# Re-timing of the embedding gathers, the split between TensorE and VectorE transposes, and the choice of pre-added quad rounds in a DLRM tower kernel

A Trainium2 kernel in raw Bass, reviewed for correctness before it was run.

## The reference

~~~python
import numpy as np
import jax
import jax.numpy as jnp
def _softmax(x, axis=-1):
    return jax.nn.softmax(x, axis=axis)
def _gelu(x):
    return jax.nn.gelu(x, approximate=True)
def _silu(x):
    return jax.nn.silu(x)
def _sigmoid(x):
    return jax.nn.sigmoid(x)
def _layernorm(x, axis=-1, eps=1e-05):
    m = jnp.mean(x, axis=axis, keepdims=True)
    v = jnp.var(x, axis=axis, keepdims=True)
    return (x - m) / jnp.sqrt(v + eps)
def _scatter_add(tgt, idx, src, axis=0):
    return tgt.at[idx].add(src)
def _segment_sum(src, seg, n):
    return jax.ops.segment_sum(src, seg, n)
kernel_name = 'mk_dlrm_tower_d1_rec_r8_2623c5'
def setup_inputs(seed: int=0):
    np.random.seed(seed)
    _w = jnp.asarray
    def _rec_inputs():
        import jax
        import jax.numpy as jnp
        _tk = jax.random.key(seed)
        dense_ctx = jax.random.normal(jax.random.fold_in(_tk, 190), (512, 16), jnp.float32)
        ids = jnp.stack([jax.random.randint(jax.random.fold_in(_tk, 200 + f), (512,), 0, v, jnp.int32) for f, v in enumerate([125000, 12500, 1000, 1000, 1000, 125000, 1250, 12500, 1250, 12500, 12500, 125000, 1000, 12500, 1250, 12500, 1250, 1000, 1250, 1250, 1250, 1250, 1250, 1250, 1000, 1250, 12500, 1000, 1000, 1000, 1250, 1250, 1000, 1000, 1000, 1000, 1000, 1000, 1250, 1250])], axis=1)
        tbl_0 = 0.05 * jax.random.normal(jax.random.fold_in(_tk, 500 + 0), (125000, 64), jnp.float32)
        tbl_1 = 0.05 * jax.random.normal(jax.random.fold_in(_tk, 500 + 1), (12500, 64), jnp.float32)
        tbl_2 = 0.05 * jax.random.normal(jax.random.fold_in(_tk, 500 + 2), (1000, 64), jnp.float32)
        tbl_3 = 0.05 * jax.random.normal(jax.random.fold_in(_tk, 500 + 3), (1000, 64), jnp.float32)
        tbl_4 = 0.05 * jax.random.normal(jax.random.fold_in(_tk, 500 + 4), (1000, 64), jnp.float32)
        tbl_5 = 0.05 * jax.random.normal(jax.random.fold_in(_tk, 500 + 5), (125000, 64), jnp.float32)
        tbl_6 = 0.05 * jax.random.normal(jax.random.fold_in(_tk, 500 + 6), (1250, 64), jnp.float32)
        tbl_7 = 0.05 * jax.random.normal(jax.random.fold_in(_tk, 500 + 7), (12500, 64), jnp.float32)
        tbl_8 = 0.05 * jax.random.normal(jax.random.fold_in(_tk, 500 + 8), (1250, 64), jnp.float32)
        tbl_9 = 0.05 * jax.random.normal(jax.random.fold_in(_tk, 500 + 9), (12500, 64), jnp.float32)
        tbl_10 = 0.05 * jax.random.normal(jax.random.fold_in(_tk, 500 + 10), (12500, 64), jnp.float32)
        tbl_11 = 0.05 * jax.random.normal(jax.random.fold_in(_tk, 500 + 11), (125000, 64), jnp.float32)
        tbl_12 = 0.05 * jax.random.normal(jax.random.fold_in(_tk, 500 + 12), (1000, 64), jnp.float32)
        tbl_13 = 0.05 * jax.random.normal(jax.random.fold_in(_tk, 500 + 13), (12500, 64), jnp.float32)
        tbl_14 = 0.05 * jax.random.normal(jax.random.fold_in(_tk, 500 + 14), (1250, 64), jnp.float32)
        tbl_15 = 0.05 * jax.random.normal(jax.random.fold_in(_tk, 500 + 15), (12500, 64), jnp.float32)
        tbl_16 = 0.05 * jax.random.normal(jax.random.fold_in(_tk, 500 + 16), (1250, 64), jnp.float32)
        tbl_17 = 0.05 * jax.random.normal(jax.random.fold_in(_tk, 500 + 17), (1000, 64), jnp.float32)
        tbl_18 = 0.05 * jax.random.normal(jax.random.fold_in(_tk, 500 + 18), (1250, 64), jnp.float32)
        tbl_19 = 0.05 * jax.random.normal(jax.random.fold_in(_tk, 500 + 19), (1250, 64), jnp.float32)
        tbl_20 = 0.05 * jax.random.normal(jax.random.fold_in(_tk, 500 + 20), (1250, 64), jnp.float32)
        tbl_21 = 0.05 * jax.random.normal(jax.random.fold_in(_tk, 500 + 21), (1250, 64), jnp.float32)
        tbl_22 = 0.05 * jax.random.normal(jax.random.fold_in(_tk, 500 + 22), (1250, 64), jnp.float32)
        tbl_23 = 0.05 * jax.random.normal(jax.random.fold_in(_tk, 500 + 23), (1250, 64), jnp.float32)
        tbl_24 = 0.05 * jax.random.normal(jax.random.fold_in(_tk, 500 + 24), (1000, 64), jnp.float32)
        tbl_25 = 0.05 * jax.random.normal(jax.random.fold_in(_tk, 500 + 25), (1250, 64), jnp.float32)
        tbl_26 = 0.05 * jax.random.normal(jax.random.fold_in(_tk, 500 + 26), (12500, 64), jnp.float32)
        tbl_27 = 0.05 * jax.random.normal(jax.random.fold_in(_tk, 500 + 27), (1000, 64), jnp.float32)
        tbl_28 = 0.05 * jax.random.normal(jax.random.fold_in(_tk, 500 + 28), (1000, 64), jnp.float32)
        tbl_29 = 0.05 * jax.random.normal(jax.random.fold_in(_tk, 500 + 29), (1000, 64), jnp.float32)
        tbl_30 = 0.05 * jax.random.normal(jax.random.fold_in(_tk, 500 + 30), (1250, 64), jnp.float32)
        tbl_31 = 0.05 * jax.random.normal(jax.random.fold_in(_tk, 500 + 31), (1250, 64), jnp.float32)
        tbl_32 = 0.05 * jax.random.normal(jax.random.fold_in(_tk, 500 + 32), (1000, 64), jnp.float32)
        tbl_33 = 0.05 * jax.random.normal(jax.random.fold_in(_tk, 500 + 33), (1000, 64), jnp.float32)
        tbl_34 = 0.05 * jax.random.normal(jax.random.fold_in(_tk, 500 + 34), (1000, 64), jnp.float32)
        tbl_35 = 0.05 * jax.random.normal(jax.random.fold_in(_tk, 500 + 35), (1000, 64), jnp.float32)
        tbl_36 = 0.05 * jax.random.normal(jax.random.fold_in(_tk, 500 + 36), (1000, 64), jnp.float32)
        tbl_37 = 0.05 * jax.random.normal(jax.random.fold_in(_tk, 500 + 37), (1000, 64), jnp.float32)
        tbl_38 = 0.05 * jax.random.normal(jax.random.fold_in(_tk, 500 + 38), (1250, 64), jnp.float32)
        tbl_39 = 0.05 * jax.random.normal(jax.random.fold_in(_tk, 500 + 39), (1250, 64), jnp.float32)
        _rk = jax.random.fold_in(_tk, 7)
        W_top1 = 0.0354441 * jax.random.normal(jax.random.fold_in(_tk, 801), (796, 512), jnp.float32)
        W_top2 = 0.0441942 * jax.random.normal(jax.random.fold_in(_tk, 802), (512, 256), jnp.float32)
        W_top3 = 0.0625 * jax.random.normal(jax.random.fold_in(_tk, 803), (256, 1), jnp.float32)
        b_top1 = jnp.zeros((512,), jnp.float32)
        b_top2 = jnp.zeros((256,), jnp.float32)
        return (dense_ctx, ids, tbl_0, tbl_1, tbl_2, tbl_3, tbl_4, tbl_5, tbl_6, tbl_7, tbl_8, tbl_9, tbl_10, tbl_11, tbl_12, tbl_13, tbl_14, tbl_15, tbl_16, tbl_17, tbl_18, tbl_19, tbl_20, tbl_21, tbl_22, tbl_23, tbl_24, tbl_25, tbl_26, tbl_27, tbl_28, tbl_29, tbl_30, tbl_31, tbl_32, tbl_33, tbl_34, tbl_35, tbl_36, tbl_37, tbl_38, tbl_39, W_top1, b_top1, W_top2, b_top2, W_top3)
    dense_ctx, ids, tbl_0, tbl_1, tbl_2, tbl_3, tbl_4, tbl_5, tbl_6, tbl_7, tbl_8, tbl_9, tbl_10, tbl_11, tbl_12, tbl_13, tbl_14, tbl_15, tbl_16, tbl_17, tbl_18, tbl_19, tbl_20, tbl_21, tbl_22, tbl_23, tbl_24, tbl_25, tbl_26, tbl_27, tbl_28, tbl_29, tbl_30, tbl_31, tbl_32, tbl_33, tbl_34, tbl_35, tbl_36, tbl_37, tbl_38, tbl_39, W_top1, b_top1, W_top2, b_top2, W_top3 = _rec_inputs()
    def _L0_rec_setup():
        import jax, jax.numpy as jnp
        import numpy as np
        def _pair_indices(num_fields):
            i_idx, j_idx = np.triu_indices(num_fields, k=1)
            return (jnp.asarray(i_idx), jnp.asarray(j_idx))
        key = jax.random.key(seed)
        k1, k2 = jax.random.split(key)
        B, F, D = (256, 40, 64)
        P = F * (F - 1) // 2
        x = jax.random.normal(k1, (B, F, D), dtype=jnp.float32)
        W = jax.random.normal(k2, (P, D, D), dtype=jnp.float32) * (1.0 / np.sqrt(D))
        return {'x': x, 'W': W}
    _L0_rec_all = _L0_rec_setup()
    _L0_rec_in = {k: v for k, v in _L0_rec_all.items() if k in ('W',)}
    del _L0_rec_all
    return {'dense_ctx': dense_ctx, 'ids': ids, 'tbl_0': tbl_0, 'tbl_1': tbl_1, 'tbl_2': tbl_2, 'tbl_3': tbl_3, 'tbl_4': tbl_4, 'tbl_5': tbl_5, 'tbl_6': tbl_6, 'tbl_7': tbl_7, 'tbl_8': tbl_8, 'tbl_9': tbl_9, 'tbl_10': tbl_10, 'tbl_11': tbl_11, 'tbl_12': tbl_12, 'tbl_13': tbl_13, 'tbl_14': tbl_14, 'tbl_15': tbl_15, 'tbl_16': tbl_16, 'tbl_17': tbl_17, 'tbl_18': tbl_18, 'tbl_19': tbl_19, 'tbl_20': tbl_20, 'tbl_21': tbl_21, 'tbl_22': tbl_22, 'tbl_23': tbl_23, 'tbl_24': tbl_24, 'tbl_25': tbl_25, 'tbl_26': tbl_26, 'tbl_27': tbl_27, 'tbl_28': tbl_28, 'tbl_29': tbl_29, 'tbl_30': tbl_30, 'tbl_31': tbl_31, 'tbl_32': tbl_32, 'tbl_33': tbl_33, 'tbl_34': tbl_34, 'tbl_35': tbl_35, 'tbl_36': tbl_36, 'tbl_37': tbl_37, 'tbl_38': tbl_38, 'tbl_39': tbl_39, 'W_top1': W_top1, 'b_top1': b_top1, 'W_top2': W_top2, 'b_top2': b_top2, 'W_top3': W_top3, 'L0_rec_W': _L0_rec_in['W']}
def reference(dense_ctx, ids, tbl_0, tbl_1, tbl_2, tbl_3, tbl_4, tbl_5, tbl_6, tbl_7, tbl_8, tbl_9, tbl_10, tbl_11, tbl_12, tbl_13, tbl_14, tbl_15, tbl_16, tbl_17, tbl_18, tbl_19, tbl_20, tbl_21, tbl_22, tbl_23, tbl_24, tbl_25, tbl_26, tbl_27, tbl_28, tbl_29, tbl_30, tbl_31, tbl_32, tbl_33, tbl_34, tbl_35, tbl_36, tbl_37, tbl_38, tbl_39, W_top1, b_top1, W_top2, b_top2, W_top3, L0_rec_W):
    import jax
    import jax.numpy as jnp
    def _L0_rec_ref(x, W):
        import jax, jax.numpy as jnp
        import numpy as np
        def _pair_indices(num_fields):
            i_idx, j_idx = np.triu_indices(num_fields, k=1)
            return (jnp.asarray(i_idx), jnp.asarray(j_idx))
        B, F, D = x.shape
        i_idx, j_idx = _pair_indices(F)
        vi = x[:, i_idx, :]
        vj = x[:, j_idx, :]
        viW = jnp.einsum('bpd,pde->bpe', vi, W)
        out = jnp.einsum('bpe,bpe->bp', viW, vj)
        return out
    e = jnp.stack([tbl_0[ids[:, 0]], tbl_1[ids[:, 1]], tbl_2[ids[:, 2]], tbl_3[ids[:, 3]], tbl_4[ids[:, 4]], tbl_5[ids[:, 5]], tbl_6[ids[:, 6]], tbl_7[ids[:, 7]], tbl_8[ids[:, 8]], tbl_9[ids[:, 9]], tbl_10[ids[:, 10]], tbl_11[ids[:, 11]], tbl_12[ids[:, 12]], tbl_13[ids[:, 13]], tbl_14[ids[:, 14]], tbl_15[ids[:, 15]], tbl_16[ids[:, 16]], tbl_17[ids[:, 17]], tbl_18[ids[:, 18]], tbl_19[ids[:, 19]], tbl_20[ids[:, 20]], tbl_21[ids[:, 21]], tbl_22[ids[:, 22]], tbl_23[ids[:, 23]], tbl_24[ids[:, 24]], tbl_25[ids[:, 25]], tbl_26[ids[:, 26]], tbl_27[ids[:, 27]], tbl_28[ids[:, 28]], tbl_29[ids[:, 29]], tbl_30[ids[:, 30]], tbl_31[ids[:, 31]], tbl_32[ids[:, 32]], tbl_33[ids[:, 33]], tbl_34[ids[:, 34]], tbl_35[ids[:, 35]], tbl_36[ids[:, 36]], tbl_37[ids[:, 37]], tbl_38[ids[:, 38]], tbl_39[ids[:, 39]]], axis=1)
    z = _L0_rec_ref(e, L0_rec_W)
    z = z.reshape(z.shape[0], -1)
    h = jnp.concatenate([z, dense_ctx], axis=1)
    h = jnp.maximum(h @ W_top1 + b_top1, 0.0)
    h = jnp.maximum(h @ W_top2 + b_top2, 0.0)
    y = h @ W_top3
    return y
_drawn_inputs = setup_inputs
def setup_inputs(seed=0):
    import zlib
    import numpy as np
    out = dict(_drawn_inputs(seed))
    spreads = {'b_top1': (0.0, 0.1), 'b_top2': (0.0, 0.1)}
    factors = {}
    for name, (base, spread) in spreads.items():
        noise = np.random.default_rng([zlib.crc32(name.encode()), seed]).standard_normal(out[name].shape)
        drawn = base * np.exp(spread * noise) if base else spread * noise
        out[name] = jnp.asarray(drawn.astype(out[name].dtype))
    for name, factor in factors.items():
        out[name] = (out[name] * factor).astype(out[name].dtype)
    return out
~~~

## The kernel before

This version passed the check below.

~~~python
from contextlib import ExitStack
import concourse.bass as bass
from concourse import mybir
F32 = mybir.dt.float32
I32 = mybir.dt.int32
I16 = mybir.dt.int16
BF16 = mybir.dt.bfloat16
ALU = mybir.AluOpType
ACT = mybir.ActivationFunctionType
ROWS = 128
BANK = 512
FIELDS = 40
DIM = 64
BATCH = 512
DENSE = 16
CHUNKS = BATCH // ROWS
UNITS = FIELDS // 2
QUAD = 32
ROUND = 4
DUO_SLOTS = 3
PROD_ROUNDS = 4
PROD_SLOTS = PROD_ROUNDS * ROUND
LAG = 2
GATHER_SLOTS = 6
W_SLOTS = 8
PAIRED = 14
QUADS = (UNITS - PAIRED) // 2
BLOCK_ROUNDS = QUAD // 4
GATHER_LEAD = 2
FOLD_LEAD = 6
FOLDED = range(9, 20)
INSIDE = 3
GATHERED_FIRST = 16
ROUND_GATHERS = [4] * 24
LATE_GATHERS = [1, 1, 2, 1, 1, 3, 1, 2, 1, 2, 1]
UNADDED = [29]
def pair_index(i, j):
    return i * FIELDS - i * (i + 1) // 2 + (j - i - 1)
HOT_FIELDS = [2, 3, 4, 12, 17, 24, 27, 28]
HOT_UNITS = len(HOT_FIELDS) // 2
LANES = 128
WARM_UP = 8
PARTS = 3
FIELD_ORDER = HOT_FIELDS + [f for f in range(FIELDS) if f not in HOT_FIELDS]
def fields_of(u):
    return FIELD_ORDER[2 * u], FIELD_ORDER[2 * u + 1]
class Plan:
    def __init__(self):
        pairs = []
        for u in range(PAIRED):
            pairs += [("pair", k, u) for k in range(u - u % 2)]
            if u % 4 == 3:
                pairs += self.mixed(u)
        full = len(pairs) // ROUND
        self.rounds = [pairs[i * ROUND:(i + 1) * ROUND] for i in range(full)]
        self.quad_start = []
        inside = pairs[full * ROUND:]
        for c in range(QUADS):
            u = PAIRED + 2 * c
            self.quad_start.append(len(self.rounds))
            if u % 4 == 2:
                inside += self.mixed(u + 1)
            if len(inside) == ROUND:
                self.rounds.append(inside)
                inside = []
            for k in range(0, u, 2):
                self.rounds.append([("low", k, c), ("low", k + 1, c), ("high", k, c), ("high", k + 1, c)])
        if inside:
            self.rounds.append(inside)
        assert all(len(r) == ROUND for r in self.rounds[:-1])
        self.duos = [d for r in self.rounds for d in r]
        self.blocks = -(-len(self.rounds) // BLOCK_ROUNDS)
        assert len(self.rounds) == BLOCK_ROUNDS * (self.blocks - 1) + 1 and ROUND * 4 + DENSE == QUAD
        self.gather_times()
        self.added = [r for r in range(self.quad_start[0], len(self.rounds)) if self.is_quad(r) and r not in UNADDED]
    def gather_times(self):
        parts = 2 * CHUNKS
        after = [0] * GATHERED_FIRST
        for r, count in enumerate(ROUND_GATHERS + LATE_GATHERS):
            after += [max(ROUND * r - 1, 1)] * count
        assert len(ROUND_GATHERS) == self.quad_start[0] + 1 and len(after) == parts * (UNITS - HOT_UNITS)
        self.gather_after = after
        for u in range(HOT_UNITS + GATHERED_FIRST // parts, UNITS):
            assert after[parts * (u + 1 - HOT_UNITS) - 1] + GATHER_LEAD <= self.transposed_at(u)
        for u in range(PAIRED, UNITS):
            assert self.transposed_at(u) // ROUND + 2 <= self.quad_start[(u - PAIRED) // 2]
    def mixed(self, u):
        return [(f"mix{n}", u - 3, u) for n in range(3)]
    def by_pe(self, u):
        return len([v for v in range(HOT_UNITS, u + 1) if v not in FOLDED])
    def is_quad(self, r):
        return self.rounds[r][0][0] == "low"
    def first_round(self, u):
        if u >= PAIRED:
            return self.quad_start[(u - PAIRED) // 2]
        return next(d for d, duo in enumerate(self.duos) if u in duo[1:]) // ROUND
    def transposed_at(self, u):
        if u <= HOT_UNITS:
            return 0
        if u >= FOLDED.start:
            gathered = self.gather_after[2 * CHUNKS * (u + 1 - HOT_UNITS) - 1] + FOLD_LEAD
            if u < FOLDED.start + INSIDE:
                return gathered
            return max(ROUND * -(-gathered // ROUND), self.transposed_at(u - 1) // ROUND * ROUND + ROUND)
        return next(d for d, duo in enumerate(self.duos) if u in duo[1:])
    def tile_pairs(self, d, half):
        kind, k, c = self.duos[d]
        if kind.startswith("mix"):
            row, columns = self.mixture(kind, k)[half]
            return tuple((fields_of(row)[half], fields_of(unit)[field], slice(0, DIM)) for unit, field in columns)
        i = fields_of(k)[half]
        if kind == "pair":
            return tuple((i, j, slice(0, DIM)) for j in fields_of(c))
        part = slice(0, DIM // 2) if kind == "low" else slice(DIM // 2, DIM)
        u = PAIRED + 2 * c
        return tuple((i, j, part) for j in fields_of(u) + fields_of(u + 1))
    def mixture(self, kind, k):
        m = k + 2
        return {
            "mix0": ((k, ((k + 1, 0), (k + 1, 1))), (m, ((m + 1, 0), (m + 1, 1)))),
            "mix1": ((m, ((m, 1), (m + 1, 1))), (k, ((k, 0), (k + 1, 0)))),
            "mix2": ((m + 1, ((m, 0), (m + 1, 1))), (k + 1, ((k, 1), (k + 1, 0)))),
        }[kind]
    def place(self, d, half):
        r, n = divmod(d, ROUND)
        row = 4 * (r % BLOCK_ROUNDS)
        if not self.is_quad(r):
            row += 2 * (n // 2)
        return r // BLOCK_ROUNDS, 2 * (n % 2) + half, row
def dlrm_tower(nc, ids, hot_ids, lane_rows, tables, w1_in, w2_in, head_in, dense_in, w_in, identity, selector, out):
    plan = Plan()
    NBLK = plan.blocks
    H1 = w1_in.shape[2]
    H2 = w2_in.shape[2]
    M1, M2 = H1 // ROWS, H2 // ROWS
    with ExitStack() as ctx:
        def sb(name, shape, dt=F32):
            return ctx.enter_context(nc.sbuf_tensor(name, shape, dt))
        def psum(name, shape):
            return ctx.enter_context(nc.psum_tensor(name, shape, F32))
        def sem(name):
            return ctx.enter_context(nc.semaphore(name))
        ids_sb = sb("ids_sb", [ROWS, CHUNKS, FIELDS], I32)
        ident = sb("ident", [ROWS, ROWS])
        select = sb("select", [ROWS, 2, 2 * QUAD])
        per_lane = lane_rows.shape[1]
        lane_rows_sb = sb("lane_rows_sb", [LANES, per_lane])
        gathered = sb("gathered", [ROWS, GATHER_SLOTS, CHUNKS, 2 * DIM])
        x = sb("x", [ROWS, UNITS, BATCH])
        x_mix = sb("x_mix", [ROWS, 4, BATCH])
        x_quad = sb("x_quad", [ROWS, 2 * QUADS, BATCH])
        x_fold = sb("x_fold", [ROWS, 2, CHUNKS, 2 * DIM])
        w = sb("w", [ROWS, W_SLOTS, ROUND, ROWS])
        prod = sb("prod", [ROWS, PROD_SLOTS, 2, BATCH])
        zT = sb("zT", [ROWS, NBLK, BATCH])
        last_z = sb("last_z", [ROWS, BATCH])
        zeros = last_z[:, :].bitcast(BF16)
        w1 = sb("w1", [ROWS, NBLK, H1])
        w2 = sb("w2", [ROWS, M1, H2])
        head = sb("head", [ROWS, M1 + M2 + M2 * QUAD])
        y_out = sb("y_out", [ROWS, BATCH // 4])
        hot = [prod[:, n // 2, n % 2, :].bitcast(BF16) for n in range(PROD_SLOTS)]
        hot += [x[:, u, :].bitcast(BF16) for u in range(HOT_UNITS, UNITS)]
        hot_tables = [prod[:, PROD_SLOTS - 1 - u, :, :] for u in range(HOT_UNITS)]
        hot_ids_sb = [prod[:, PROD_SLOTS - 1 - HOT_UNITS - u // 2, u % 2, :].bitcast(I16) for u in range(HOT_UNITS)]
        hot_rest = [x_quad[:, 2 * u:2 * u + 2, :] for u in range(QUADS)] + [zT[:, 0:2, :]]
        hot_last = [zT[:, 2 + u, :].bitcast(BF16) for u in range(HOT_UNITS)]
        assert HOT_UNITS * per_lane <= len(hot) and HOT_UNITS <= len(hot_rest) and 2 + HOT_UNITS < NBLK
        h1 = [prod[:, m // 2, m % 2, :] for m in range(M1)]
        h2 = [prod[:, M1 // 2 + m // 2, m % 2, :] for m in range(M2)]
        batch_halves = [slice(0, BATCH // 2), slice(BATCH // 2, BATCH)]
        b1, b2, w3 = head[:, 0:M1], head[:, M1:M1 + M2], head[:, M1 + M2:]
        y_ps = psum("y_ps", [ROWS, DUO_SLOTS, 2, BANK])
        z_ps = psum("z_ps", [ROWS, BANK])
        t_ps = psum("t_ps", [ROWS, BANK])
        hot_ps = [y_ps[:, 2, 0, :], y_ps[:, 2, 1, :], y_ps[:, 1, 0, :], t_ps[:, :]][4 - HOT_UNITS:]
        h1_ps = [t_ps[:, :], y_ps[:, 0, 0, :], y_ps[:, 0, 1, :], y_ps[:, 1, 0, :]]
        h2_ps = [[y_ps[:, 1, 1, :], y_ps[:, 2, 0, :]], h1_ps[0:2]]
        out_ps = y_ps[:, 2, 1, 0:BATCH // 4]
        first_ps = z_ps
        assert M1 == len(h1_ps) and M2 == len(h2_ps[0])
        ids_loaded = sem("ids_loaded")
        ident_loaded = sem("ident_loaded")
        select_loaded = sem("select_loaded")
        head_loaded = sem("head_loaded")
        w1_loaded = sem("w1_loaded")
        dense_loaded = sem("dense_loaded")
        first_half_loaded = sem("first_half_loaded")
        lane_rows_loaded = sem("lane_rows_loaded")
        hot_ids_loaded = [sem(f"hot_ids_loaded{u}") for u in range(HOT_UNITS)]
        hot_tables_loaded = [sem(f"hot_tables_loaded{u}") for u in range(HOT_UNITS)]
        zeros_ready = sem("zeros_ready")
        hot_ready = sem("hot_ready")
        rest_ready = sem("rest_ready")
        last_ready = sem("last_ready")
        hot_picked = sem("hot_picked")
        w_loaded = [sem(f"w_loaded{s}") for s in range(W_SLOTS)]
        unit_gathered = [sem(f"unit_gathered{s}") for s in range(GATHER_SLOTS)]
        unit_transposed = sem("unit_transposed")
        unit_folded = sem("unit_folded")
        x_ready = sem("x_ready")
        quad_ready = sem("quad_ready")
        mix_ready = sem("mix_ready")
        y_ready = sem("y_ready")
        prod_ready = sem("prod_ready")
        added = sem("added")
        accumulated = [sem(f"accumulated{n}") for n in range(PROD_ROUNDS)]
        summed = sem("summed")
        z_saved = sem("z_saved")
        last_copied = sem("last_copied")
        h1_summed = sem("h1_summed")
        h1_ready = sem("h1_ready")
        h2_summed = sem("h2_summed")
        h2_ready = sem("h2_ready")
        out_summed = sem("out_summed")
        out_ready = sem("out_ready")
        out_stored = sem("out_stored")
        block = ctx.enter_context(nc.Block())
        def upper(numbers):
            return numbers.bitcast(BF16)[:, :, 1::2]
        def copy_last(engine, m):
            for q in range(4):
                at = m * QUAD + ROUND * q
                engine.dma_start(zT[at:at + ROUND, NBLK - 1, :],
                                 last_z[q * QUAD:q * QUAD + ROUND, :]).then_inc(last_copied, 16)
        @block.sync
        def _(sp):
            for u in range(HOT_UNITS):
                sp.dma_start(hot_ids_sb[u],
                             hot_ids[u:u + 1, :].broadcast_to([LANES, 2 * BATCH])).then_inc(hot_ids_loaded[u], 16)
                if u == 0:
                    sp.wait_ge(hot_ids_loaded[0], 16)
            sp.dma_start(ident[:, :], identity).then_inc(ident_loaded, 16)
            for r in range(len(plan.rounds)):
                slot = r % W_SLOTS
                if r == 0:
                    sp.wait_ge(x_ready, 1)
                if r >= W_SLOTS:
                    sp.wait_ge(y_ready, ROUND * (r - W_SLOTS + 1))
                duos = len(plan.rounds[r])
                sp.dma_start(w[:, slot, 0:duos, :],
                             w_in[:, ROUND * r:ROUND * r + duos, :]).then_inc(w_loaded[slot], 16)
            sp.wait_ge(z_saved, NBLK)
            for m in range(M1 // 2):
                copy_last(sp, m)
            sp.wait_ge(out_ready, 1)
            sp.dma_start(out.rearrange("(q b) o -> q (b o)", q=4), y_out[0:ROWS:QUAD, :]).then_inc(out_stored, 16)
            sp.wait_ge(out_stored, 16)
        @block.gpsimd
        def _(pool):
            pool.wait_ge(ids_loaded, 16)
            def gather(g):
                u, part = divmod(g, 2 * CHUNKS)
                s, c = divmod(part, CHUNKS)
                f = fields_of(u)[s]
                slot = u % GATHER_SLOTS
                if part == 0 and u >= HOT_UNITS + GATHER_SLOTS:
                    pool.wait_ge(x_ready, u - GATHER_SLOTS + 1)
                if plan.gather_after[g - first]:
                    pool.wait_ge(prod_ready, plan.gather_after[g - first])
                nc.gpsimd.indirect_dma_start(
                    gathered[:, slot, c, s * DIM:(s + 1) * DIM], None, tables[f][:, :],
                    bass.IndirectOffsetOnAxis(ap=ids_sb[:, c, f:f + 1], axis=0),
                ).then_inc(unit_gathered[slot], 16)
            first = 2 * CHUNKS * HOT_UNITS
            done = 0
            def gather_up_to(products):
                start = done
                end = start
                while end < len(plan.gather_after) and plan.gather_after[end] < products:
                    gather(first + end)
                    end += 1
                return end
            for r in range(len(plan.rounds)):
                if r in plan.added:
                    done = gather_up_to(ROUND * r + ROUND - 1)
                    nth = plan.added.index(r)
                    low = ROUND * r % PROD_SLOTS
                    pool.wait_ge(prod_ready, ROUND * r + 3)
                    if nth >= PROD_ROUNDS:
                        pool.wait_ge(accumulated[nth % PROD_ROUNDS], 16 * (nth // PROD_ROUNDS))
                    nc.gpsimd.dma_start(prod[:, low, :, :], prod[:, low + 2, :, :],
                                        accum_op=ALU.add).then_inc(accumulated[nth % PROD_ROUNDS], 16)
                    done = gather_up_to(ROUND * r + ROUND)
                    pool.wait_ge(prod_ready, ROUND * r + 4)
                    nc.gpsimd.tensor_tensor(prod[:, low + 1, :, :], prod[:, low + 1, :, :], prod[:, low + 3, :, :],
                                            ALU.add).then_inc(added, 1)
                else:
                    done = gather_up_to(ROUND * r + ROUND)
        @block.scalar
        def _(act):
            act.dma_start(lane_rows_sb[:, :], lane_rows).then_inc(lane_rows_loaded, 16)
            act.dma_start(ids_sb[:, :, :], ids).then_inc(ids_loaded, 16)
            half = per_lane // 2 * DIM
            for s, f in enumerate(fields_of(0)):
                act.dma_start(hot_tables[0][:, s, :half], tables[f][:, :half]).then_inc(first_half_loaded, 16)
            for s, f in enumerate(fields_of(0)):
                act.dma_start(hot_tables[0][:, s, half:], tables[f][:, half:]).then_inc(hot_tables_loaded[0], 16)
            act.wait_ge(hot_ids_loaded[0], 16)
            for u in range(1, HOT_UNITS):
                for s, f in enumerate(fields_of(u)):
                    act.dma_start(hot_tables[u][:, s, :], tables[f]).then_inc(hot_tables_loaded[u], 16)
            act.dma_start(select[:, :, :], selector).then_inc(select_loaded, 16)
            act.dma_start(head[:, :], head_in).then_inc(head_loaded, 16)
            for m in range(M1):
                act.dma_start(zT[(m + 1) * QUAD - DENSE:(m + 1) * QUAD, NBLK - 1, :],
                              dense_in).then_inc(dense_loaded, 16)
            def save_x(u):
                if u < HOT_UNITS:
                    act.wait_ge(hot_picked, u + 1)
                    nc.scalar.copy(x[:, u, :], hot_ps[u]).then_inc(x_ready, 1)
                elif u not in FOLDED:
                    act.wait_ge(unit_transposed, plan.by_pe(u))
                    bank = first_ps if u == HOT_UNITS else t_ps
                    nc.scalar.copy(x[:, u, :], bank[:, :]).then_inc(x_ready, 1)
                else:
                    act.wait_ge(unit_folded, u - FOLDED.start + 1)
                    for e in range(ROWS // QUAD):
                        for b in range(ROWS // QUAD):
                            to = x[e * QUAD:(e + 1) * QUAD, u, :].rearrange("e (c b) -> e c b", c=CHUNKS)
                            last = nc.scalar.copy(to[:, :, b * QUAD:(b + 1) * QUAD],
                                                  x_fold[b * QUAD:(b + 1) * QUAD, u % 2, :, e * QUAD:(e + 1) * QUAD])
                    last.then_inc(x_ready, 1)
                if u >= PAIRED:
                    act.wait_ge(x_ready, u + 1)
                    for s in range(2):
                        for h in range(2):
                            n = 2 * (u % 2) + s
                            last = nc.scalar.copy(x_quad[n * QUAD:(n + 1) * QUAD, u - PAIRED - u % 2 + h, :],
                                                  x[s * DIM + h * QUAD:s * DIM + (h + 1) * QUAD, u, :])
                    last.then_inc(quad_ready, 1)
            def save_mixture(k):
                if k:
                    before = next(d for d, duo in enumerate(plan.duos) if duo[0] == "mix2" and duo[1] == k - 4)
                    act.wait_ge(prod_ready, before + 1)
                act.wait_ge(x_ready, k + 4)
                for n, kind in enumerate(("mix1", "mix2")):
                    for half, (_, columns) in enumerate(plan.mixture(kind, k)):
                        for side, (unit, field) in enumerate(columns):
                            copied = nc.scalar.copy(x_mix[side * DIM:(side + 1) * DIM, 2 * n + half, :],
                                                    x[field * DIM:(field + 1) * DIM, unit, :])
                copied.then_inc(mix_ready, 1)
            def save_z(b):
                act.wait_ge(summed, BLOCK_ROUNDS * (b + 1))
                nc.scalar.copy(zT[:, b, :], z_ps[:, :]).then_inc(z_saved, 1)
            for r in range(len(plan.rounds)):
                for d in range(ROUND * r, ROUND * r + len(plan.rounds[r])):
                    for u in range(UNITS):
                        if plan.transposed_at(u) == d:
                            save_x(u)
                            if u % 4 == 3:
                                save_mixture(u - 3)
                if r == 12:
                    act.dma_start(w1[:, :, :], w1_in).then_inc(w1_loaded, 16)
                    act.dma_start(w2[:, :, :], w2_in).then_inc(w1_loaded, 16)
                if (r - LAG) % BLOCK_ROUNDS == BLOCK_ROUNDS - 1 and r >= LAG:
                    save_z((r - LAG) // BLOCK_ROUNDS)
            if (len(plan.rounds) - LAG) // BLOCK_ROUNDS < NBLK - 1:
                save_z(NBLK - 2)
            act.wait_ge(summed, len(plan.rounds))
            nc.scalar.copy(last_z[:, :], z_ps[:, :]).then_inc(z_saved, 1)
            act.wait_ge(z_saved, NBLK)
            for m in range(M1 // 2, M1):
                copy_last(act, m)
            act.wait_ge(head_loaded, 16)
            for m in range(M1):
                act.wait_ge(h1_summed, m + 1)
                nc.scalar.activation(h1[m], h1_ps[m], ACT.Relu, bias=b1[:, m:m + 1]).then_inc(h1_ready, 1)
            for n, part in enumerate(batch_halves):
                for m in range(M2):
                    act.wait_ge(h2_summed, M2 * n + m + 1)
                    nc.scalar.activation(h2[m][:, part], h2_ps[n][m][:, part], ACT.Relu,
                                         bias=b2[:, m:m + 1]).then_inc(h2_ready, 1)
            act.wait_ge(out_summed, 2)
            nc.scalar.copy(y_out[:, :], out_ps).then_inc(out_ready, 1)
        @block.vector
        def _(dve):
            def one_hot(u, chunks):
                dve.wait_ge(hot_ids_loaded[u], 16)
                for q in chunks:
                    nc.vector.tensor_scalar(hot[per_lane * u + q], hot_ids_sb[u], lane_rows_sb[:, q:q + 1], None,
                                            ALU.is_equal).then_inc(hot_ready, 1)
            half = per_lane // 2
            def split_rest(u, columns):
                nc.vector.tensor_tensor(hot_rest[u][:, :, columns], hot_tables[u][:, :, columns],
                                        upper(hot_tables[u])[:, :, columns], ALU.subtract).then_inc(rest_ready, 1)
            def split_last(u, columns):
                nc.vector.tensor_tensor(hot_last[u].rearrange("p (s n) -> p s n", s=2)[:, :, columns],
                                        hot_rest[u][:, :, columns], upper(hot_rest[u])[:, :, columns],
                                        ALU.subtract).then_inc(last_ready, 1)
            nc.vector.memset(zeros[:, :], 0.0).then_inc(zeros_ready, 1)
            dve.wait_ge(lane_rows_loaded, 16)
            every = list(range(per_lane))
            lower_half, upper_half = slice(0, half * DIM), slice(half * DIM, per_lane * DIM)
            one_hot(0, every[:half])
            dve.wait_ge(first_half_loaded, 32)
            split_rest(0, lower_half)
            dve.wait_ge(hot_tables_loaded[0], 32)
            split_rest(0, upper_half)
            one_hot(0, every[half:])
            dve.wait_ge(rest_ready, 1)
            split_last(0, lower_half)
            dve.wait_ge(rest_ready, 2)
            split_last(0, upper_half)
            for u in range(1, HOT_UNITS):
                early = 3 if u == 1 else 0
                one_hot(u, every[:early])
                dve.wait_ge(hot_tables_loaded[u], 32)
                split_rest(u, slice(0, per_lane * DIM))
                one_hot(u, every[early:])
                dve.wait_ge(rest_ready, u + 2)
                split_last(u, slice(0, per_lane * DIM))
            def fold_unit(u):
                turn = (u - HOT_UNITS) // GATHER_SLOTS + 1
                dve.wait_ge(unit_gathered[u % GATHER_SLOTS], 16 * 2 * CHUNKS * turn)
                dve.wait_ge(x_ready, u - 1)
                nc.vector.transpose(x_fold[:, u % 2, :, :],
                                    gathered[:, u % GATHER_SLOTS, :, :]).then_inc(unit_folded, 1)
            have = {"x": 0, "quads": 0}
            for d, (kind, k, c) in enumerate(plan.duos):
                r = d // ROUND
                for u in FOLDED:
                    if plan.transposed_at(u) == d:
                        fold_unit(u)
                if kind in ("low", "high"):
                    if c >= have["quads"]:
                        have["quads"] = c + 1
                        dve.wait_ge(quad_ready, 2 * have["quads"])
                    n = 2 * c if kind == "low" else 2 * c + 1
                    factor = x_quad[:, n:n + 1, :].broadcast_to([ROWS, 2, BATCH])
                else:
                    if c >= have["x"]:
                        have["x"] = c + 1
                        dve.wait_ge(x_ready, have["x"])
                    if kind == "pair":
                        factor = x[:, c:c + 1, :].broadcast_to([ROWS, 2, BATCH])
                    elif kind == "mix0":
                        factor = x[:, k + 1:k + 4:2, :]
                    else:
                        dve.wait_ge(mix_ready, k // 4 + 1)
                        n = 0 if kind == "mix1" else 2
                        factor = x_mix[:, n:n + 2, :]
                dve.wait_ge(y_ready, d + 1)
                if d % ROUND == 0 and r >= PROD_ROUNDS:
                    dve.wait_ge(summed, r - PROD_ROUNDS + 1)
                nc.vector.tensor_tensor(prod[:, d % PROD_SLOTS, :, :], y_ps[:, d % DUO_SLOTS, :, :], factor,
                                        ALU.mult).then_inc(prod_ready, 1)
        @block.tensor
        def _(pe):
            def pick_rows(u, q, part):
                for s in range(2):
                    if part == PARTS - 1:
                        at = s * per_lane * DIM + q * DIM
                        weights = hot_last[u][:, at:at + DIM]
                    else:
                        weights = upper((hot_tables[u], hot_rest[u])[part])[:, s, q * DIM:(q + 1) * DIM]
                    last = nc.tensor.matmul(hot_ps[u][s * DIM:(s + 1) * DIM, :], weights,
                                            hot[per_lane * u + q][:, s * BATCH:(s + 1) * BATCH],
                                            start=q == 0 and part == 0,
                                            stop=q == per_lane - 1 and part == PARTS - 1)
                return last
            def warm_up():
                pe.wait_ge(zeros_ready, 1)
                for _ in range(WARM_UP):
                    nc.tensor.matmul(y_ps[:, 0, 0, :], zeros[:, 0:ROWS], zeros[:, 0:BANK], start=True, stop=True)
            def pick_first():
                half = per_lane // 2
                pe.wait_ge(first_half_loaded, 32)
                for q in range(half):
                    pe.wait_ge(hot_ready, q + 1)
                    pick_rows(0, q, 0)
                pe.wait_ge(rest_ready, 1)
                for q in range(half):
                    pick_rows(0, q, 1)
                pe.wait_ge(hot_tables_loaded[0], 32)
                pe.wait_ge(rest_ready, 2)
                for q in range(half, per_lane):
                    pe.wait_ge(hot_ready, q + 1)
                    pick_rows(0, q, 0)
                    pick_rows(0, q, 1)
                pe.wait_ge(last_ready, 1)
                for q in range(half):
                    pick_rows(0, q, 2)
                pe.wait_ge(last_ready, 2)
                for q in range(half, per_lane):
                    last = pick_rows(0, q, 2)
                last.then_inc(hot_picked, 1)
            def pick_unit(u):
                early = 3 if u == 1 else 0
                pe.wait_ge(hot_tables_loaded[u], 32)
                for q in range(early):
                    pe.wait_ge(hot_ready, per_lane * u + q + 1)
                    pick_rows(u, q, 0)
                pe.wait_ge(rest_ready, u + 2)
                for q in range(per_lane):
                    if q >= early:
                        pe.wait_ge(hot_ready, per_lane * u + q + 1)
                        pick_rows(u, q, 0)
                    pick_rows(u, q, 1)
                if u == HOT_UNITS - 1:
                    transpose_unit(HOT_UNITS)
                pe.wait_ge(last_ready, u + 2)
                for q in range(per_lane):
                    last = pick_rows(u, q, 2)
                last.then_inc(hot_picked, 1)
            def transpose_unit(u):
                turn = (u - HOT_UNITS) // GATHER_SLOTS + 1
                if u == HOT_UNITS:
                    pe.wait_ge(ident_loaded, 16)
                pe.wait_ge(unit_gathered[u % GATHER_SLOTS], 16 * 2 * CHUNKS * turn)
                if u == HOT_UNITS:
                    bank = first_ps
                else:
                    bank = t_ps
                    pe.wait_ge(x_ready, u)
                for c in range(CHUNKS):
                    last = nc.tensor.transpose(bank[:, c * ROWS:(c + 1) * ROWS],
                                               gathered[:, u % GATHER_SLOTS, c, :], ident[:, :])
                last.then_inc(unit_transposed, 1)
            have = {"x": 0}
            def interact(d):
                kind, k, c = plan.duos[d]
                r = d // ROUND
                if d % ROUND == 0:
                    pe.wait_ge(w_loaded[r % W_SLOTS], 16 * (r // W_SLOTS + 1))
                units = [row for row, _ in plan.mixture(kind, k)] if kind.startswith("mix") else [k, k]
                need = max(units) + 1
                if d == 1:
                    need = max(need, HOT_UNITS - 1)
                if need > have["x"]:
                    pe.wait_ge(x_ready, need)
                    have["x"] = need
                if d >= DUO_SLOTS:
                    pe.wait_ge(prod_ready, d - DUO_SLOTS + 1)
                for half in range(2):
                    rows = slice(half * DIM, half * DIM + DIM)
                    last = nc.tensor.matmul(y_ps[:, d % DUO_SLOTS, half, :], w[rows, r % W_SLOTS, d % ROUND, :],
                                            x[rows, units[half], :], start=True, stop=True)
                last.then_inc(y_ready, 1)
            def sum_round(r):
                b, _, row = plan.place(ROUND * r, 0)
                quad = plan.is_quad(r)
                if row == 0 and b:
                    pe.wait_ge(z_saved, b)
                closes = row == QUAD - 4 or r == len(plan.rounds) - 1
                if r in plan.added:
                    nth = plan.added.index(r)
                    pe.wait_ge(added, nth + 1)
                    pe.wait_ge(accumulated[nth % PROD_ROUNDS], 16 * (nth // PROD_ROUNDS + 1))
                    duos = range(ROUND * r, ROUND * r + 2)
                else:
                    duos = range(ROUND * r, ROUND * r + len(plan.rounds[r]))
                    pe.wait_ge(prod_ready, duos[-1] + 1)
                for d in duos:
                    for half in range(2):
                        _, q, row = plan.place(d, half)
                        last = nc.tensor.matmul(z_ps[q * QUAD:(q + 1) * QUAD, :],
                                                select[:, 1 if quad else 0, QUAD - row:2 * QUAD - row],
                                                prod[:, d % PROD_SLOTS, half, :],
                                                start=(r % BLOCK_ROUNDS == 0 and d < ROUND * r + 2),
                                                stop=closes and d >= duos[-1] - 1)
                last.then_inc(summed, 1)
            def layer1(m, blocks, first=False, last=False):
                for b in blocks:
                    rows = slice(m * QUAD, (m + 1) * QUAD) if b == NBLK - 1 else slice(0, ROWS)
                    done = nc.tensor.matmul(h1_ps[m], w1[rows, b, m * ROWS:(m + 1) * ROWS], zT[rows, b, :],
                                            start=first and b == blocks[0], stop=last and b == blocks[-1])
                return done
            warm_up()
            for r in range(len(plan.rounds)):
                for d in range(ROUND * r, ROUND * r + len(plan.rounds[r])):
                    for u in range(UNITS):
                        if plan.transposed_at(u) == d:
                            if u == 0:
                                pick_first()
                            elif u < HOT_UNITS:
                                pick_unit(u)
                            elif u > HOT_UNITS and u not in FOLDED:
                                transpose_unit(u)
                    interact(d)
                if r == LAG:
                    pe.wait_ge(select_loaded, 16)
                if r >= LAG:
                    sum_round(r - LAG)
            pe.wait_ge(w1_loaded, 32)
            full = list(range(NBLK - 1))
            pe.wait_ge(z_saved, NBLK - 2)
            layer1(0, full[:-1], first=True)
            sum_round(len(plan.rounds) - LAG)
            pe.wait_ge(prod_ready, ROUND * (len(plan.rounds) - 1) + 1)
            layer1(1, full[:1], first=True)
            sum_round(len(plan.rounds) - 1)
            pe.wait_ge(z_saved, NBLK - 1)
            layer1(0, full[-1:])
            layer1(1, full[1:])
            for m in range(2, M1 - 1):
                layer1(m, full, first=True)
            pe.wait_ge(dense_loaded, 16 * M1)
            pe.wait_ge(last_copied, 16 * 4 * M1)
            for m in range(M1 - 1):
                layer1(m, [NBLK - 1], last=True).then_inc(h1_summed, 1)
            layer1(M1 - 1, [NBLK - 1], first=True)
            layer1(M1 - 1, full, last=True).then_inc(h1_summed, 1)
            def layer2(n, m):
                for k in range(M1):
                    if n == 0 and m == 0:
                        pe.wait_ge(h1_ready, k + 1)
                    last = nc.tensor.matmul(h2_ps[n][m][:, batch_halves[n]], w2[:, k, m * ROWS:(m + 1) * ROWS],
                                            h1[k][:, batch_halves[n]], start=(k == 0), stop=(k == M1 - 1))
                last.then_inc(h2_summed, 1)
            def layer3(n):
                for k in range(M2):
                    pe.wait_ge(h2_ready, M2 * n + k + 1)
                    for q in (2 * n, 2 * n + 1):
                        last = nc.tensor.matmul(out_ps[q * QUAD:(q + 1) * QUAD, :], w3[:, k * QUAD:(k + 1) * QUAD],
                                                h2[k][:, q * ROWS:(q + 1) * ROWS],
                                                start=(k == 0), stop=(k == M2 - 1))
                last.then_inc(out_summed, 1)
            layer2(0, 0)
            layer2(0, 1)
            layer2(1, 0)
            pe.wait_ge(head_loaded, 16)
            layer3(0)
            layer2(1, 1)
            layer3(1)
def kernel(**inputs):
    import numpy as np
    import concourse.bacc as bacc
    from concourse.bass_utils import run_bass_kernel_spmd
    plan = Plan()
    identity = np.eye(ROWS, dtype=np.float32)
    selector = np.zeros((ROWS, 2, 2 * QUAD), np.float32)
    for e in range(ROWS):
        selector[e, 0, QUAD + e // DIM] = 1.0
        selector[e, 1, QUAD + e // QUAD] = 1.0
    W = np.asarray(inputs["L0_rec_W"])
    w_rows = np.zeros((ROWS, len(plan.duos), ROWS), np.float32)
    W_top1 = np.asarray(inputs["W_top1"])
    w1_rows = np.zeros((ROWS, plan.blocks, W_top1.shape[1]), np.float32)
    parts = [(m, slice(m * ROWS, (m + 1) * ROWS)) for m in range(W_top1.shape[1] // ROWS)]
    for d in range(len(plan.duos)):
        for half in range(2):
            b, q, row = plan.place(d, half)
            for side, pair in enumerate(plan.tile_pairs(d, half)):
                i, j, part = pair
                p = pair_index(min(i, j), max(i, j))
                n = part.stop - part.start
                w_rows[half * DIM:(half + 1) * DIM, d, side * n:(side + 1) * n] = (W[p] if i < j else W[p].T)[:, part]
                if b < plan.blocks - 1:
                    w1_rows[q * QUAD + row + side, b] = W_top1[p]
                else:
                    for m, columns in parts:
                        w1_rows[m * QUAD + ROUND * q + row + side, b, columns] = W_top1[p, columns]
    pairs = FIELDS * (FIELDS - 1) // 2
    for m, columns in parts:
        w1_rows[(m + 1) * QUAD - DENSE:(m + 1) * QUAD, plan.blocks - 1, columns] = W_top1[pairs:, columns]
    def by_rows(a):
        a = np.asarray(a)
        return a.reshape(-1, ROWS, a.shape[-1] if a.ndim > 1 else 1).transpose(1, 0, 2)
    w2_rows = by_rows(inputs["W_top2"])
    w3_rows = np.zeros((ROWS, w2_rows.shape[2] // ROWS, QUAD), np.float32)
    w3_rows[:, :, 0] = by_rows(inputs["W_top3"])[:, :, 0]
    head = np.concatenate([by_rows(inputs[n])[:, :, 0] for n in ("b_top1", "b_top2")]
                          + [w3_rows.reshape(ROWS, -1)], axis=1)
    nc = bacc.Bacc("TRN2", target_bir_lowering=False, num_devices=1)
    arrays = {}
    def given(name, array):
        array = np.ascontiguousarray(array)
        arrays[name] = array
        return nc.dram_tensor(name, array.shape, mybir.dt.from_np(array.dtype), kind="ExternalInput").ap()
    hot_rows = inputs[f"tbl_{HOT_FIELDS[0]}"].shape[0]
    per_lane = -(-hot_rows // LANES)
    lane_rows = np.arange(LANES * per_lane, dtype=np.float32).reshape(LANES, -1)
    hot_ids = np.ascontiguousarray(np.asarray(inputs["ids"])[:, HOT_FIELDS].T).view(np.int16)[:, ::2]
    hot_ids = hot_ids.reshape(HOT_UNITS, 2 * BATCH)
    assert LANES * per_lane < 2 ** 15
    def table(f):
        rows = np.asarray(inputs[f"tbl_{f}"])
        if f in HOT_FIELDS:
            rows = np.concatenate([rows, np.zeros((LANES * per_lane - len(rows), DIM), np.float32)])
            rows = rows.reshape(LANES, per_lane * DIM)
        return given(f"in_tbl_{f}", rows)
    tables = [table(f) for f in range(FIELDS)]
    ids = given("ids_rows", np.asarray(inputs["ids"]).reshape(CHUNKS, ROWS, FIELDS).transpose(1, 0, 2))
    out = nc.dram_tensor("out_0", (BATCH, 1), F32, kind="ExternalOutput").ap()
    dlrm_tower(nc, ids, given("hot_ids", hot_ids), given("lane_rows", lane_rows), tables, given("w1_rows", w1_rows), given("w2_rows", w2_rows), given("head_rows", head),
               given("dense_rows", np.asarray(inputs["dense_ctx"]).T), given("w_rows", w_rows),
               given("identity", identity), given("selector", selector), out)
    r = run_bass_kernel_spmd(nc, [arrays], core_ids=[0])
    return r.results[0]["out_0"]
~~~

## The change

The change lets the first 100 indirect gathers start without waiting for products, paced by a small GpSimd memset after each, and ties only the last 28 to round boundaries. Units 9 to 11 go back to TensorE transposes, so VectorE folds only units 12 to 19, at positions derived from an estimated landing time `gather_due`. Six quad rounds are left out of the GpSimd pre-addition so that GpSimd has time for the late gathers. TensorE sums all four duos of those rounds itself.

~~~diff
--- before.py
+++ after.py
@@ -25,16 +25,15 @@
 W_SLOTS = 8
 PAIRED = 14
 QUADS = (UNITS - PAIRED) // 2
 BLOCK_ROUNDS = QUAD // 4
-GATHER_LEAD = 2
-FOLD_LEAD = 6
-FOLDED = range(9, 20)
+FOLD_LEAD = 2
+FOLDED = range(12, 20)
 INSIDE = 3
-GATHERED_FIRST = 16
-ROUND_GATHERS = [4] * 24
-LATE_GATHERS = [1, 1, 2, 1, 1, 3, 1, 2, 1, 2, 1]
-UNADDED = [29]
+GATHERED_FREE = 100
+LANDING = 4
+LATE_GATHERS = [4, 1, 4, 3, 1, 4, 1, 4, 1, 4, 1]
+UNADDED = [24, 26, 27, 29, 31, 33]
 def pair_index(i, j):
     return i * FIELDS - i * (i + 1) // 2 + (j - i - 1)
 HOT_FIELDS = [2, 3, 4, 12, 17, 24, 27, 28]
 HOT_UNITS = len(HOT_FIELDS) // 2
@@ -74,17 +73,16 @@
         self.gather_times()
         self.added = [r for r in range(self.quad_start[0], len(self.rounds)) if self.is_quad(r) and r not in UNADDED]
     def gather_times(self):
         parts = 2 * CHUNKS
-        after = [0] * GATHERED_FIRST
-        for r, count in enumerate(ROUND_GATHERS + LATE_GATHERS):
-            after += [max(ROUND * r - 1, 1)] * count
-        assert len(ROUND_GATHERS) == self.quad_start[0] + 1 and len(after) == parts * (UNITS - HOT_UNITS)
+        after = [0] * GATHERED_FREE
+        for n, count in enumerate(LATE_GATHERS):
+            after += [ROUND * (self.quad_start[0] + 1 + n) - 1] * count
+        assert len(after) == parts * (UNITS - HOT_UNITS)
         self.gather_after = after
-        for u in range(HOT_UNITS + GATHERED_FIRST // parts, UNITS):
-            assert after[parts * (u + 1 - HOT_UNITS) - 1] + GATHER_LEAD <= self.transposed_at(u)
-        for u in range(PAIRED, UNITS):
-            assert self.transposed_at(u) // ROUND + 2 <= self.quad_start[(u - PAIRED) // 2]
+        self.gather_due = [max(n - 13, 0) * 11 // 10 for n in range(GATHERED_FREE)] + [d + LANDING for d in after[GATHERED_FREE:]]
+        for u in range(FOLDED.start, UNITS):
+            assert self.transposed_at(u) < ROUND * self.first_round(u) + ROUND
     def mixed(self, u):
         return [(f"mix{n}", u - 3, u) for n in range(3)]
     def by_pe(self, u):
         return len([v for v in range(HOT_UNITS, u + 1) if v not in FOLDED])
@@ -97,9 +95,9 @@
     def transposed_at(self, u):
         if u <= HOT_UNITS:
             return 0
         if u >= FOLDED.start:
-            gathered = self.gather_after[2 * CHUNKS * (u + 1 - HOT_UNITS) - 1] + FOLD_LEAD
+            gathered = self.gather_due[2 * CHUNKS * (u + 1 - HOT_UNITS) - 1] + FOLD_LEAD
             if u < FOLDED.start + INSIDE:
                 return gathered
             return max(ROUND * -(-gathered // ROUND), self.transposed_at(u - 1) // ROUND * ROUND + ROUND)
         return next(d for d, duo in enumerate(self.duos) if u in duo[1:])
@@ -158,8 +156,9 @@
         w1 = sb("w1", [ROWS, NBLK, H1])
         w2 = sb("w2", [ROWS, M1, H2])
         head = sb("head", [ROWS, M1 + M2 + M2 * QUAD])
         y_out = sb("y_out", [ROWS, BATCH // 4])
+        idle = sb("idle", [ROWS, 256])
         hot = [prod[:, n // 2, n % 2, :].bitcast(BF16) for n in range(PROD_SLOTS)]
         hot += [x[:, u, :].bitcast(BF16) for u in range(HOT_UNITS, UNITS)]
         hot_tables = [prod[:, PROD_SLOTS - 1 - u, :, :] for u in range(HOT_UNITS)]
         hot_ids_sb = [prod[:, PROD_SLOTS - 1 - HOT_UNITS - u // 2, u % 2, :].bitcast(I16) for u in range(HOT_UNITS)]
@@ -261,8 +260,10 @@
                 nc.gpsimd.indirect_dma_start(
                     gathered[:, slot, c, s * DIM:(s + 1) * DIM], None, tables[f][:, :],
                     bass.IndirectOffsetOnAxis(ap=ids_sb[:, c, f:f + 1], axis=0),
                 ).then_inc(unit_gathered[slot], 16)
+                if g - first < GATHERED_FREE:
+                    nc.gpsimd.memset(idle[:, :], 0.0)
             first = 2 * CHUNKS * HOT_UNITS
             done = 0
             def gather_up_to(products):
                 start = done
~~~

## The check

The check is the build for the chip, then a run in the instruction-level simulator with its race detector on. The run must end, and the outputs must be finite and agree with the reference within bounds. The ways it can end:

A. it passes
B. a data race: two accesses to the same memory (SBUF, PSUM or DRAM) that nothing orders, a PSUM bank conflict among them
C. a semaphore race: a wait that different increments can meet, or an increment or clear that is not ordered with a wait and can change what the wait sees
D. deadlock or hang: instructions wait on each other for ever, whether the build finds the cycle, the simulator stops, or the run times out
E. NaN or inf turns up in an output or on the way
F. wrong values: finite, but they differ from the reference by more than the check allows
G. a read of memory that was never written or still holds another tile's data, or an access out of bounds
H. the build refuses the kernel: no space, an operand or instruction that the hardware rules do not allow, or a check of the builder such as low-precision accumulation
I. the chip stops the program with an error

## The review, before the run

**Plan arithmetic.** There are 49 rounds, and `quad_start` is [23, 31, 39]. `LATE_GATHERS` sums to 28, so `after` has 128 entries, equal to 8 × 16. `transposed_at` for units 12 to 19 gives 65, 74, 83, 92, 104, 116, 132, 144. The new assert allows values below 72, 84, 96, 96, 128, 128, 160, 160, so it holds. First uses at d=69 (unit 12), 81 (unit 13) and 93 (mix0 of units 12 to 15) come later. Units 5 to 11 sit at 11, 15, 21, 30, 38, 46, 56. The order stays monotone, so `x_ready` still counts units in order. No removed constant is still referenced.

**Deadlock around round 23.** The dropped assert kept two rounds of slack before a quad, and unit 15 now lands at d=92.
- VectorE folds 15 before product 92. It waits only for `x_ready` 14 and for unit 15's gathers, which themselves wait for `x_ready` 10.
- ScalarE then copies x and saves the mixture. TensorE needs `x_ready` 16 only at d=95, and VectorE at d=93. No cycle.

**Late gathers.** Unit 16 completes issue at `prod_ready` 95 and is folded at d=104. Unit 17 is 107 against 116, unit 18 is 123 against 132, unit 19 is 135 against 144. Each trigger precedes its fold. The slot waits at part 0 are `x_ready` 12, 13 and 14 for units 17, 18 and 19, all met long before. GpSimd may stall among the free gathers, at most on `x_ready` 11 (unit 10, d=46). Its first added round is 25.

**`gathered` slots.** Units 4 to 9 fill six fresh slots. From unit 10, `pool.wait_ge(x_ready, u - GATHER_SLOTS + 1)` follows the ScalarE copy, which follows the transpose or fold that read the slot. `unit_gathered` turns are 1, 2, 3 × 128. A new turn cannot increment before the old wait has passed.

**`t_ps`.** Units 9 to 11 wait `x_ready` u, so the previous copy has left the bank. `by_pe` gives 6, 7, 8, matching the increments of `unit_transposed`.

**`x_fold`.** It now starts at unit 12. `dve.wait_ge(x_ready, u - 1)` covers reuse by unit u−2.

**One-hots in `x[:, 4..19]`.** TensorE has finished them before `hot_picked` 4, which ScalarE awaits earlier in its stream.

**Unadded rounds.** `added` is 25, 28, 30, 32 and 34 to 47, 18 rounds. GpSimd and TensorE both index `accumulated` and `added` through this list.
- Round 24 now opens block 3 unadded. Only d=96 and 97 have `start`, once for each of the four quadrants; d=98 and 99 add to the same rows. That matches the has-written rule in the Trainium skill, "PSUM — Partial Sum Buffer".
- `pe.wait_ge(prod_ready, duos[-1] + 1)` covers all four duos.
- `prod` reuse still waits on `summed`, which follows the accumulate DMA and the add.

**`z_ps`.** Block reuse still waits `z_saved`. ScalarE reaches each `save_z` before any later fold it could block on.

**Space.** The tensors come to about 198,000 bytes per partition with the extra 1 KiB. The Trainium skill, "SBUF — State Buffer", gives about 208 KiB usable.

**Numerics.** Only the order of summation changes. The fp32 TensorE transpose was already used for units 4 to 8.

**Least trusted place.** `nc.gpsimd.memset(idle[:, :], 0.0)` writes the same bytes 100 times with no semaphore between writes. Nobody reads `idle`. Each GpSimd core writes only its own partitions, and the hazard stated in the Trainium skill, "GPSIMD Engine Reference", is a read of another core's partitions. TensorE's `warm_up` already rewrites one bank eight times with no wait and passes. A detector that reports write-after-write within GpSimd would still object, and no code here rules that out for this engine.

Chances: A 0.71, B 0.17, C 0.02, D 0.04, E 0.01, F 0.02, G 0.01, H 0.01, I 0.01.

Forecast: A

## The result

The version failed with a data race.

~~~text
RaceCondition: Single-core race (core 0)
WRITE(idle) without proper synchronization with prior op WRITE(idle) which is Pool instruction #6, but this WRITE is only synchronized with Pool instructions through #4.
Prior Instruction I-167 :  PL Memset out=[dt.float32@idle_set:[[256, 128], [1, 256]]] mode=Const constant=0 
Current Instruction I-171 :  PL Memset out=[dt.float32@idle_set:[[256, 128], [1, 256]]] mode=Const constant=0 
~~~

## The repair

A later version passed the same check. Against the failing version:

~~~diff
--- before.py
+++ after.py
@@ -262,7 +262,7 @@
                     bass.IndirectOffsetOnAxis(ap=ids_sb[:, c, f:f + 1], axis=0),
                 ).then_inc(unit_gathered[slot], 16)
                 if g - first < GATHERED_FREE:
-                    nc.gpsimd.memset(idle[:, :], 0.0)
+                    nc.gpsimd.nop(cycle_cnt=1500)
             first = 2 * CHUNKS * HOT_UNITS
             done = 0
             def gather_up_to(products):
~~~

## Why

**The fault.** The change adds one scratch tensor, `idle = sb("idle", [ROWS, 256])`, and writes all of it after each early gather:

`if g - first < GATHERED_FREE:`
`nc.gpsimd.memset(idle[:, :], 0.0)`

`GATHERED_FREE` is 100, so the same 128 × 256 region is written 100 times by one engine. The memset carries no `then_inc`, so no semaphore counts its completion. The gather beside it increments `unit_gathered[slot]`, but that counts the DMA's landing and says nothing about the memset.

**No wait stands between the early writes.** Inside `gather` there are two waits.
- `if plan.gather_after[g - first]:` is false for the first 100 gathers, because `after = [0] * GATHERED_FREE`.
- `if part == 0 and u >= HOT_UNITS + GATHER_SLOTS:` first holds at unit 10, which is gather 48 counted from 0.

After the one `pool.wait_ge(ids_loaded, 16)` at the start, gathers 0 to 47 therefore issue with their memsets and no written GpSimd wait between them. The later waits on `x_ready` count ScalarE copies. They do not order one memset after another either.

**How the message follows.** The detector takes a memset, finds an earlier memset that wrote the same bytes, and asks whether the later one is ordered behind it. It reports that the earlier one is Pool instruction #6 and that the later one is synchronised "only ... through #4". Both printed instructions have the same output pattern, `[[256, 128], [1, 256]]`, and the same constant 0. It is a write after write on one engine, and program order was not accepted as an order between them.

**The repair.** One line changes: the memset becomes `nc.gpsimd.nop(cycle_cnt=1500)`. This names no operand, so nothing writes `idle` any more and the pair of accesses is gone. This cures the race: the conflicting accesses themselves no longer exist. The delay after each early gather is kept in another form. `idle` stays allocated with no user in the code shown, which costs 1 KiB per partition.

**What is cleared.** Everything else in the change stays in the version that passed: the new gather schedule, `gather_due`, `FOLD_LEAD`, the move of units 9 to 11 to TensorE, and the longer `UNADDED` list. None of them caused this message. With the nop as pacing, they also pass the whole check.

**What is not settled.**
- The message does not say which instructions #4 and #6 are in the loop, or what gives the later memset its order through #4. Nothing in the code shown is a semaphore for it.
- A memset with `then_inc` and a wait before the next one, or a separate region for each memset, might also satisfy the detector (not run).
- How long each memset took against the nop is not shown.

## On a chip

Probably no harm to the output: every memset writes the same constant 0.0 and no line reads `idle`, so any order of the writes leaves the same bytes. The GpSimd page that the review cites adds that a core starts the next instruction when it finishes its own share of the last, and that each core serves its own 16 partitions. This rests on the code and that page; no chip run is shown.

## The review in hindsight

The review named the right line and the right mechanism as its least trusted place, gave B 0.17, and still forecast A.

The weak step is "TensorE's `warm_up` already rewrites one bank eight times with no wait and passes." That is a precedent for another engine. It was used for GpSimd without checking whether any GpSimd write in the passing version was repeated unguarded.

None is. The only GpSimd compute write there is the `tensor_tensor` into `prod`. Reuse of a `prod` slot waits through `prod_ready` on VectorE's product, which itself waited on `summed`.

The kernel also declines to trust program order at places on VectorE and ScalarE, there for a read after a write. `dve.wait_ge(rest_ready, 1)` waits on VectorE's own increment, and `act.wait_ge(x_ready, u + 1)` waits on ScalarE's own.

"Nobody reads `idle`" bears on values. It does not bear on a check that reports write against write. The review's own sentence "no code here rules that out for this engine" left the suspicion open, yet B was given only 0.17.

The rest of its tracing, over schedule, slots, banks and counts, agrees with the repaired version passing.

## What to carry to other kernels

When an instruction is added only to spend time, check what it writes: a scratch tensor rewritten on GpSimd with no wait or explicit drain to order the writes is a data race to this detector, even when the value is constant and nobody reads it. Do not carry an unguarded rewrite that passes on TensorE over to GpSimd. For pacing, prefer an instruction without a memory operand; here `nc.gpsimd.nop(cycle_cnt=1500)` passed where the memset failed.
